# A change to a kernel

A Trainium2 kernel in raw Bass. Each change is traced through the code before it is run; then its result is given, and at the end why.

## The inputs

The reference program's inputs, by name, type and shape:

~~~text
x: float32 [32, 64, 512]
ctx_4096: float32 [32, 64, 512]
g_xattn: float32 [1]
g_ffn: float32 [1]
L0_xattn_Wq: float32 [4096, 512]
L0_xattn_Wk: float32 [1024, 512]
L0_xattn_Wv: float32 [1024, 512]
L0_xattn_Wd: float32 [512, 4096]
L0_ffn_qweight: int32 [512, 384]
L0_ffn_weight_scale: float32 [512, 1]
L0_ffn_weight_zero_point: float32 [512, 1]
L0_ffn_bias: float32 [512]
~~~

## The kernel

This version passes the check below. Parts that the changes do not touch are left out, as marked.

~~~python
from contextlib import ExitStack
import concourse.bass as bass
from concourse import mybir
F32 = mybir.dt.float32
F16 = mybir.dt.float16
I32 = mybir.dt.int32
ALU = mybir.AluOpType
ACT = mybir.ActivationFunctionType
AX = mybir.AxisListType
P = 128
B, S, D = 32, 64, 512
HEADS, GROUPS, DK = 32, 8, 128
HPG = HEADS // GROUPS
KC = D // P
TOKENS = B * S
BT = 512
BLOCKS = TOKENS // BT
TILES = BT // P
BPB = BT // S
PAIRS = HPG // 2
# ... lines 21 to 27 stand in the diff
Q_SCALE = 2.0 ** -15
K_SCALE = 2.0 ** -20
P_SCALE = 2.0 ** 10
AV_SCALE = 2.0 ** -10
SCORE_UNSCALE = 1.0 / (XN_SCALE * W_SCALE * Q_SCALE * W_SCALE * W_SCALE * K_SCALE) * DK ** -0.5
# ... lines 33 to 35 left out
RSQRT_MAGIC = 0x5F3759DF
def build(nc, x, ctxT, wqT, wkT, wvT, wdT, g_x, g_f, qw, w_scale, w_zero, bias, out):
    with ExitStack() as stack:
        def sb(name, shape, dt=F32):
            return stack.enter_context(nc.sbuf_tensor(name, shape, dt))
        def bank(name):
            return stack.enter_context(nc.psum_tensor(name, [P, BT], F32))
        def sem(name):
            return stack.enter_context(nc.semaphore(name))
        xacc = sb("xacc", [P, BLOCKS * TILES, D])
        xT = sb("xT", [P, 2, KC, TOKENS], F16)
        cT = sb("cT", [P, 2, KC, TOKENS], F16)
        raw_q = sb("raw_q", [P, HPG, KC, DK])
        raw_k = sb("raw_k", [P, KC, DK])
        raw_v = sb("raw_v", [P, KC, DK])
# ... lines 51 to 62 left out
        att = sb("att", [P, 2, HPG, BT], F16)
        shared = sb("shared", [P, 4096])
        c_raw = shared[:, :].rearrange("p (s n) -> p s n", s=2)
        ff_raw = shared[:, 0:1536].bitcast(I32).rearrange("p (c n) -> p c n", c=3)
        ff_w = shared[:, 1536:2560].bitcast(F16).rearrange("p (j n) -> p j n", j=4)
        ff_rows = shared[:, 2560:4096].rearrange("p (r n) -> p r n", r=3)
# ... lines 69 to 75 stand in the diff
        row_sum = sb("row_sum", [P, PAIRS, BPB])
        row_inv = sb("row_inv", [P, PAIRS, BPB])
        gates = sb("gates", [P, 2])
# ... lines 79 to 93 left out
        c_pow = sb("c_pow", [P, BLOCKS])
        c_inv = sb("c_inv", [P, BLOCKS])
        c_mul = sb("c_mul", [P, BLOCKS])
# ... lines 97 to 104 stand in the diff
        py = [bank("py0"), bank("py1")]
        av = [bank("av0"), bank("av1")]
        ps = bank("ps")
# ... lines 108 to 124 left out
        w_red_ok = sem("w_red_ok")
# ... lines 126 to 128 left out
        w_mul_ok = sem("w_mul_ok")
# ... lines 130 to 136 left out
        c_max_ok, c_red_ok, c_grd_ok, c_pow_ok, c_inv_ok, c_mul_ok = [
            sem(s) for s in ("c_max_ok", "c_red_ok", "c_grd_ok", "c_pow_ok", "c_inv_ok", "c_mul_ok")]
        c_hi, c_lo = sem("c_hi"), sem("c_lo")
# ... lines 140 to 145 stand in the diff
        xT_mm = sem("xT_mm")
        xT_ok = sem("xT_ok")
        q_mm, q_hi, q_lo = sem("q_mm"), sem("q_hi"), sem("q_lo")
        k_mm, k_hi, k_lo = sem("k_mm"), sem("k_hi"), sem("k_lo")
        v_mm, v_hi, v_lo = sem("v_mm"), sem("v_hi"), sem("v_lo")
# ... lines 151 to 160 left out
        av_mm, av_hi, av_lo = sem("av_mm"), sem("av_hi"), sem("av_lo")
        y_mm, y_ok = sem("y_mm"), sem("y_ok")
# ... lines 163 to 169 stand in the diff
                eng.wait_ge(s, count)
        def groups(eng, step):
            for tb in range(BLOCKS):
                step(0, tb, True, False)
            with eng.Fori(1, GROUPS - 1) as g:
                for tb in range(BLOCKS):
                    step(g, tb, False, False)
            for tb in range(BLOCKS):
                step(GROUPS - 1, tb, False, True)
# ... lines 179 to 185 stand in the diff
        @block.sync
        def _(sp):
            def load_x(tb):
                sp.dma_start(xacc[:, tb * TILES:(tb + 1) * TILES, :],
                             x[tb * TILES:(tb + 1) * TILES].rearrange("t p d -> p t d")).then_inc(x_ld[tb], 16)
            def load_ctx(tb):
                wait(sp, c_scaled, tb - 1)
                wait(sp, c_lo, 4 * (tb - 1))
                sp.dma_start(c_raw[:, tb % 2, :], ctxT[tb]).then_inc(c_ld[tb], 16)
            def load_q(g):
                sp.dma_start(raw_q[:, :, :, :], wqT[g].rearrange("p (h k n) -> p h k n", h=HPG, k=KC)).then_inc(wq_ld, 16)
            def load_kv(g):
                sp.dma_start(raw_k[:, :, :], wkT[g].rearrange("p (k n) -> p k n", k=KC)).then_inc(wkv_ld, 16)
                sp.dma_start(raw_v[:, :, :], wvT[g].rearrange("p (k n) -> p k n", k=KC)).then_inc(wkv_ld, 16)
            def load_d(g):
                sp.dma_start(raw_d[:, :, :], wdT[g].rearrange("p (h n) -> p h n", h=HPG)).then_inc(wd_ld, 16)
            def duplicate_v(m, par):
                sp.wait_ge(v_hi, m + 1)
                sp.wait_ge(v_lo, m + 1)
                for half in range(2):
# ... lines 206 to 220 stand in the diff
            duplicate_v(0, 0)
            load_ctx(2)
            def step(g, tb, first, last):
                _, tbm, m = following(g, tb)
                if first and tb == 1:
                    load_ctx(3)
# ... lines 227 to 261 left out
        def _(pool):
# ... lines 263 to 272 left out
            def reduce_ctx(tb):
                pool.wait_ge(c_max_ok, tb + 1)
                pool.partition_all_reduce(c_all[:, tb:tb + 1], c_max[:, tb:tb + 1], P,
                                          bass.bass_isa.ReduceOp.max).then_inc(c_red_ok, 1)
            def reduce_w(maxima, cols):
                pool.wait_ge(w_max_ok, maxima)
                pool.sem_inc(w_max_seen, 1)
# ... lines 280 to 357 stand in the diff
            def split_wd(g):
                wait(act, y_mm, 16 * g)
                for h in range(HPG):
                    act.activation(wd[:, HI, h, :], raw_d[:, h, :], ACT.Copy, scale=w_mul[:, 3:4]).then_inc(wd_hi, 1)
            def q_part(m, h):
                act.wait_ge(q_mm, 4 * m + h + 1)
                act.activation(q[:, HI, :, h, :], pa[h % 2][:, :].rearrange("p (b s) -> p b s", b=BPB), ACT.Copy,
                               scale=Q_SCALE).then_inc(q_hi, 1)
            def k_part(m):
                act.wait_ge(k_mm, m + 1)
                act.activation(k[:, HI, :], pa[0][:, :], ACT.Copy, scale=K_SCALE).then_inc(k_hi, 1)
            def v_part(m, par):
                act.wait_ge(v_mm, m + 1)
                wait(act, v_dup_ld[1 - par], 32 * (m + par))
                act.activation(v_nat[:, :, HI, :], pa[1][:, :].rearrange("p (t n) -> p t n", t=TILES), ACT.Copy,
                               scale=K_SCALE).then_inc(v_hi, 1)
            def ln_hi(t, summed):
                act.wait_ge(xn_ok, t + 1)
                wait(act, xT_mm, t - SLOTS + 1)
                act.activation(xh[:, t % SLOTS, HI, :], xn[:, t % SLOTS, :], ACT.Copy,
                               accum_out=x_sum[:, t - BLOCKS * TILES:t - BLOCKS * TILES + 1] if summed else None).then_inc(x_hi, 1)
            def ln_out(t):
                act.wait_ge(xT_mm, t + 1)
                at = t % (BLOCKS * TILES) * P
                act.copy(xT[:, :, :, at:at + P],
                         av[t % 2][:, :].bitcast(F16).rearrange("p (c k n) -> p c k n", c=2, k=KC)).then_inc(xT_ok, 1)
# ... lines 384 to 386 left out
            def p_part(n, p):
                act.wait_ge(norm_ok, 2 * n + p + 1)
                act.copy(pr[:, p, :, HI, :], sc[:, p, :, :]).then_inc(p_hi, 1)
# ... lines 390 to 393 left out
            def av_part(n, j):
                act.wait_ge(av_mm, 4 * n + j + 1)
                for bb in range(2):
                    at = (2 * j + bb) * S
                    last = act.activation(att[:, HI, :, at:at + S],
# ... lines 399 to 489 stand in the diff
                dve.wait_ge(red_ok, count)
                dve.tensor_scalar(guarded[:, cols], raw[:, cols], 1e-30, None, ALU.max).then_inc(grd_ok, 1)
                dve.wait_ge(grd_ok, count)
                dve.tensor_scalar(pow2[:, cols].bitcast(I32), guarded[:, cols].bitcast(I32), EXPONENT, None,
                                  ALU.bitwise_and).then_inc(pow_ok, 1)
                dve.wait_ge(pow_ok, count)
                dve.reciprocal(inverse[:, cols], pow2[:, cols]).then_inc(inv_ok_, 1)
                dve.wait_ge(inv_ok_, count)
                dve.tensor_scalar(factor[:, cols], inverse[:, cols], W_SCALE, None, ALU.mult).then_inc(mul_ok, 1)
            def ctx_max(tb):
                dve.wait_ge(c_ld[tb], 16)
                dve.tensor_reduce(c_max[:, tb:tb + 1], c_raw[:, tb % 2, :], AX.X, ALU.max,
                                  apply_absolute_value=True).then_inc(c_max_ok, 1)
            def ctx_scale(tb):
                power_of_two(c_all, c_grd, c_pow, c_inv, c_mul, slice(tb, tb + 1),
                             c_red_ok, c_grd_ok, c_pow_ok, c_inv_ok, c_mul_ok, tb + 1)
            def weight_max(g, which):
# ... lines 507 to 520 left out
            def weight_scale(g, cols, count):
                power_of_two(w_all, w_grd, w_pow, w_inv, w_mul, cols,
                             w_red_ok, w_grd_ok, w_pow_ok, w_inv_ok, w_mul_ok, count)
            def weight_products(g, count):
                for i in range(2):
                    dve.tensor_tensor(w_prod[:, i:i + 1], w_pow[:, 2 * i:2 * i + 1], w_pow[:, 2 * i + 1:2 * i + 2],
                                      ALU.mult).then_inc(w_prod_ok, 1)
                dve.wait_ge(w_mul_ok, count)
# ... lines 529 to 542 left out
            def split_wq(g, h):
                dve.wait_ge(wq_hi, 4 * g + h + 1)
                lo_part(wq[:, LO, h, :, :], raw_q[:, h, :, :], w_mul[:, 0:1], wq[:, HI, h, :, :], wq_lo)
            def split_wk(g):
                dve.wait_ge(wk_hi, g + 1)
                lo_part(wk[:, LO, :, :], raw_k[:, :, :], w_mul[:, 1:2], wk[:, HI, :, :], wk_lo)
            def split_wv(g):
                dve.wait_ge(wv_hi, g + 1)
                lo_part(wv[:, LO, :, :], raw_v[:, :, :], w_mul[:, 2:3], wv[:, HI, :, :], wv_lo)
# ... lines 552 to 555 left out
            def q_part(m, h):
                dve.wait_ge(q_hi, 4 * m + h + 1)
                lo_part(q[:, LO, :, h, :], pa[h % 2][:, :].rearrange("p (b s) -> p b s", b=BPB), Q_SCALE,
                        q[:, HI, :, h, :], q_lo)
            def k_part(m):
                dve.wait_ge(k_hi, m + 1)
                lo_part(k[:, LO, :], pa[0][:, :], K_SCALE, k[:, HI, :], k_lo)
            def v_part(m):
                dve.wait_ge(v_hi, m + 1)
                lo_part(v_nat[:, :, LO, :], pa[1][:, :].rearrange("p (t n) -> p t n", t=TILES), K_SCALE,
                        v_nat[:, :, HI, :], v_lo)
# ... lines 567 to 599 left out
            def y_part(n, tb, j):
                dve.wait_ge(y_mm, 4 * n + j + 1)
                t = tb * TILES + j
                dve.scalar_tensor_tensor(out=xacc[:, t, :], in0=py[j % 2][:, :], scalar=f_y[:, tb:tb + 1],
                                         in1=xacc[:, t, :], op0=ALU.mult, op1=ALU.add).then_inc(y_ok, 1)
            def ln_bn(tb, t, second):
                if second:
                    dve.wait_ge(y_ok, 4 * (BLOCKS * (GROUPS - 1) + tb) + t + 1)
# ... lines 608 to 611 left out
                dve.bn_stats(bn[:, t, :], xacc[:, tb * TILES + t, :]).then_inc(bn_ok, 1)
            def ln_stats(tb, second):
                call = tb + (BLOCKS if second else 0)
                for t in range(TILES):
# ... lines 616 to 647 stand in the diff
            def ffn_weights():
                dve.wait_ge(ff_ld, 64)
                for j, (word, shift) in enumerate(((0, 0), (0, 6), (1, 0), (2, 0))):
                    dve.tensor_scalar(xn[:, j % 2, :].bitcast(I32), ff_raw[:, word, :], shift, 63,
# ... lines 652 to 720 stand in the diff
                    unscale(g, slice(tb, tb + 1), 2 * (tb + 1))
# ... lines 722 to 727 stand in the diff
                normalise(n, 0)
                if ahead:
# ... lines 730 to 778 stand in the diff
                        if j < 2:
                            split_wq(g + 1, 2 * j)
                            split_wq(g + 1, 2 * j + 1)
                        elif j == 2:
                            split_wk(g + 1)
                            split_wv(g + 1)
                    if first and tb < 2 and j == 0:
# ... lines 786 to 805 stand in the diff
                for i in range(count):
                    for a, b in PASSES:
                        last = pe.matmul(out, stationary(a, i), moving(b, i),
                                         start=(i == 0 and (a, b) == PASSES[0]),
                                         stop=(i == count - 1 and (a, b) == PASSES[-1]))
                return last
            def q_unit(gm, tbm, m, h, in_first):
                pe.wait_ge(wq_hi, 4 * gm + h + 1)
                pe.wait_ge(wq_lo, 4 * gm + h + 1)
                if h == 0:
                    if in_first:
                        pe.wait_ge(xT_ok, TILES * (tbm + 1))
                    wait(pe, k_hi, m)
                    wait(pe, k_lo, m)
                elif h == 1:
                    wait(pe, v_hi, m)
                    wait(pe, v_lo, m)
# ... lines 823 to 825 left out
                product(pa[h % 2][:, :], lambda a, i: wq[:, a, h, i, :], lambda b, i: xT[:, b, i, toks(tbm)],
                        KC).then_inc(q_mm, 1)
            def k_unit(gm, tbm, m, in_first):
# ... lines 829 to 836 stand in the diff
                        KC).then_inc(k_mm, 1)
            def v_unit(gm, tbm, m, tiles):
# ... lines 839 to 894 left out
            def ln_transpose(t, av_before):
                pe.wait_ge(x_hi, t + 1)
                pe.wait_ge(x_lo, t + 1)
                wait(pe, xT_ok, t - 1)
                wait(pe, av_hi, av_before)
                wait(pe, av_lo, av_before)
                bank16 = av[t % 2][:, :].bitcast(F16)
                for c in (HI, LO):
                    for i in range(KC):
                        if t < BLOCKS * TILES:
                            part = xh[:, t % SLOTS, c, i * P:(i + 1) * P]
                        else:
                            part = xh[:, t % SLOTS, c, :].rearrange("p (i j) -> p j i", j=KC)[:, i, :]
# ... lines 908 to 923 stand in the diff
            for t in range(TILES):
# ... lines 925 to 932 stand in the diff
            ln_transpose(TILES + 3, 0)
            def step(g, tb, first, last):
                n = 4 * g + tb
# ... lines 936 to 991 stand in the diff
    from concourse.bass_utils import run_bass_kernel_spmd
    a = {name: np.asarray(v) for name, v in inputs.items()}
    laid = {
        "x": a["x"].reshape(BLOCKS * TILES, P, D),
        "ctxT": a["ctx_4096"].reshape(BLOCKS, BT, KC, P).transpose(0, 3, 2, 1).reshape(BLOCKS, P, KC * BT),
        "wqT": a["L0_xattn_Wq"].reshape(GROUPS, HPG, DK, KC, P).transpose(0, 4, 1, 3, 2).reshape(GROUPS, P, HPG * KC * DK),
# ... lines 998 to 1015 left out
~~~

## The check

Each version is built for the chip and then run in the instruction-level simulator with its race detector on. The run must end, and the outputs must be finite and agree with the reference within bounds. A version can fail by a data race, a semaphore race, a deadlock, NaN or inf, wrong values, a read of memory that it has not written, or a refusal by the build. The simulator fills memory that was never written with NaN and refuses most reads of bytes that still belong to an earlier tile.

## Change 1, to the kernel above

~~~diff
--- before.py
+++ after.py
@@ -21,7 +21,7 @@
 HI, LO = 0, 1
 PASSES = ((HI, HI), (HI, LO), (LO, HI))
 SLOTS = 3
-FFN_POOL_TILES = 2 * TILES
+FFN_POOL_TILES = BLOCKS * TILES - 1
 LN_EPS = 1e-5
 XN_SCALE = 2.0 ** 8
 W_SCALE = 2.0 ** 12
@@ -69,7 +69,7 @@
         ZERO_ROW, SCALE_ROW, BIAS_ROW = range(3)
         xn = sb("xn", [P, SLOTS, D])
         xh = sb("xh", [P, SLOTS, 2, D], F16)
-        xs = [raw_k[:, :, :].rearrange("p k n -> p (k n)"), raw_v[:, :, :].rearrange("p k n -> p (k n)")]
+        xs = [raw_q[:, i, :, :].rearrange("p k n -> p (k n)") for i in range(HPG)]
         ident = sb("ident", [P, P], F16)
         mask = sb("mask", [P, 1, S])
         row_max = sb("row_max", [P, PAIRS, BPB])
@@ -97,8 +97,10 @@
         bn = sb("bn", [P, TILES, 6])
         mv = sb("mv", [P, TILES, 2])
         var_e = sb("var_e", [P, TILES])
-        rs = sb("rs", [P, 5, TILES])
-        rs_t = sb("rs_t", [P, 2, TILES])
+        half_var = sb("half_var", [P, TILES])
+        rs_bits = sb("rs_bits", [P, TILES], I32)
+        rs = sb("rs", [P, 3, TILES])
+        rs_t = sb("rs_t", [P, TILES])
         rstd = sb("rstd", [P, TILES])
         x_sum = sb("x_sum", [P, BLOCKS * TILES])
         pa = [bank("pa0"), bank("pa1")]
@@ -140,6 +142,7 @@
         c_scaled = sem("c_scaled")
         bn_ok = sem("bn_ok")
         mv_ok = sem("mv_ok")
+        seed_ok = sem("seed_ok")
         rs_ok = sem("rs_ok")
         xn_ok = sem("xn_ok")
         x_hi, x_lo = sem("x_hi"), sem("x_lo")
@@ -163,7 +166,7 @@
         ffw_int, ffw_ok = sem("ffw_int"), sem("ffw_ok")
         row_ok = sem("row_ok")
         f_mm = sem("f_mm")
-        f_zero, f_scaled, xb_ok = sem("f_zero"), sem("f_scaled"), sem("xb_ok")
+        f_scaled, xb_ok, xr_ok = sem("f_scaled"), sem("xb_ok"), sem("xr_ok")
         out_pool, out_dve = sem("out_pool"), sem("out_dve")
         def wait(eng, s, count):
             if not isinstance(count, int) or count > 0:
@@ -179,7 +182,13 @@
         def following(g, tb):
             return (g, tb + 1, 4 * g + tb + 1) if tb + 1 < BLOCKS else (g + 1, 0, 4 * g + BLOCKS)
         def scales(g):
-            return g + 2
+            return g + 3
+        def ln_tiles(tb, first, last):
+            if first and tb < 2:
+                return (tb + 2) * TILES
+            return (BLOCKS + tb - 1) * TILES if last and tb > 0 else None
+        def ffn_bank(t):
+            return (py if t < TILES else pa)[t % 2]
         def toks(tb):
             return slice(tb * BT, (tb + 1) * BT)
         block = stack.enter_context(nc.Block())
@@ -206,15 +215,15 @@
                     for src in range(2):
                         sp.dma_start(v_dup[half * S:(half + 1) * S, par, src::2, :, :],
                                      v_nat[src * S:(src + 1) * S, :, :, :]).then_inc(v_dup_ld[par], 16)
-            load_q(0)
             for t in range(TILES):
                 sp.dma_start(xacc[:, t, :], x[t]).then_inc(x0_ld[t], 16)
+            load_q(0)
             load_kv(0)
+            load_ctx(0)
+            load_x(1)
             load_d(0)
             sp.dma_start(gates[:, 0:1], g_x.partition_broadcast(P)).then_inc(g_ld, 16)
             sp.dma_start(gates[:, 1:2], g_f.partition_broadcast(P)).then_inc(g_ld, 16)
-            load_ctx(0)
-            load_x(1)
             load_ctx(1)
             load_x(2)
             load_x(3)
@@ -280,78 +289,111 @@
                 pool.partition_all_reduce(w_all[:, cols], w_max[:, cols], P,
                                           bass.bass_isa.ReduceOp.max).then_inc(w_red_ok, 1)
             def ctx_lo(tb):
-                pool.wait_ge(c_hi, tb + 1)
-                pool.wait_ge(c_scaled, tb + 1)
                 for kc in range(KC):
+                    pool.wait_ge(c_scaled, KC * tb + kc + 1)
                     pool.tensor_tensor(cT[:, LO, kc, toks(tb)], c_raw[:, tb % 2, kc * BT:(kc + 1) * BT],
                                        cT[:, HI, kc, toks(tb)], ALU.subtract).then_inc(c_lo, 1)
             def ln_lo(t):
                 pool.wait_ge(x_hi, t + 1)
                 pool.tensor_tensor(xh[:, t % SLOTS, LO, :], xn[:, t % SLOTS, :], xh[:, t % SLOTS, HI, :],
                                    ALU.subtract).then_inc(x_lo, 1)
+            def ln_rstd(call):
+                pool.wait_ge(seed_ok, 4 * (call + 1))
+                count = 12 * call
+                def chained(ins):
+                    nonlocal count
+                    count += 1
+                    ins.then_inc(rs_ok, 1)
+                    pool.wait_ge(rs_ok, count)
+                for i in range(3):
+                    y = rs[:, i, :]
+                    chained(pool.tensor_tensor(rs_t[:, :], y, y, ALU.mult))
+                    chained(pool.tensor_tensor(rs_t[:, :], rs_t[:, :], half_var[:, :], ALU.mult))
+                    chained(pool.tensor_scalar(rs_t[:, :], rs_t[:, :], 1.5, 1.0 if i < 2 else XN_SCALE,
+                                               ALU.add, ALU.mult))
+                    chained(pool.tensor_tensor(rs[:, i + 1, :] if i < 2 else rstd[:, :], rs_t[:, :], y, ALU.mult))
+            def residual(t):
+                if t == 0:
+                    pool.wait_ge(row_ok, 3)
+                pool.wait_ge(xn_ok, BLOCKS * TILES + t + 1)
+                pool.tensor_tensor(xacc[:, t, :], xacc[:, t, :], ff_rows[:, BIAS_ROW, :], ALU.add).then_inc(xb_ok, 1)
+            def ffn_add(t):
+                pool.wait_ge(xr_ok, t + 1)
+                pool.wait_ge(f_scaled, t + 1)
+                pool.tensor_tensor(xacc[:, t, :], xacc[:, t, :], xs[t % HPG], ALU.add).then_inc(out_pool, 1)
             pool.wait_ge(const_ok, 3)
+            ln_rstd(0)
+            for t in range(2):
+                ln_lo(t)
+            pool.wait_ge(x_lo, 2)
             reduce_w(1, slice(0, 1))
             pool.wait_ge(w_red_ok, 1)
-            for t in range(3):
-                ln_lo(t)
-            pool.wait_ge(x_lo, 3)
-            reduce_w(4, slice(1, 4))
+            reduce_w(3, slice(1, 3))
             pool.wait_ge(w_red_ok, 2)
-            ln_lo(3)
-            pool.wait_ge(x_lo, 4)
             reduce_ctx(0)
             pool.wait_ge(c_red_ok, 1)
             ctx_lo(0)
-            for t in range(TILES, 2 * TILES):
-                ln_lo(t)
+            ln_rstd(1)
+            ln_lo(TILES)
+            ln_lo(TILES + 1)
+            pool.wait_ge(x_lo, TILES + 2)
+            reduce_w(4, slice(3, 4))
+            pool.wait_ge(w_red_ok, 3)
+            ln_lo(TILES + 2)
+            ln_lo(TILES + 3)
             pool.wait_ge(x_lo, 2 * TILES)
             reduce_ctx(1)
+            pool.wait_ge(c_red_ok, 2)
+            ln_rstd(2)
             def step(g, tb, first, last):
+                ln = ln_tiles(tb, first, last)
+                if last and ln is not None:
+                    ln_rstd(ln // TILES)
+                if ln is not None:
+                    ln_lo(ln)
+                    ln_lo(ln + 1)
                 if first and tb < 3:
-                    if tb > 0:
-                        pool.wait_ge(x_lo, (tb + 1) * TILES)
-                        reduce_ctx(tb + 1)
-                    pool.wait_ge(c_red_ok, tb + 2)
                     ctx_lo(tb + 1)
+                if ln is not None:
+                    ln_lo(ln + 2)
+                    ln_lo(ln + 3)
                 if first and tb < 2:
-                    for t in range(TILES):
-                        ln_lo((tb + 2) * TILES + t)
+                    pool.wait_ge(c_lo, KC * (tb + 2))
+                    pool.wait_ge(x_lo, ln + TILES)
+                    reduce_ctx(tb + 2)
+                    pool.wait_ge(c_red_ok, tb + 3)
+                if first and tb == 0:
+                    ln_rstd(3)
                 if not last and tb == 1:
-                    if first:
-                        pool.wait_ge(x_lo, BLOCKS * TILES)
                     reduce_w(4 * (g + 2), slice(0, 4))
-                if last and tb > 1:
-                    for t in range((tb - 2) * TILES, (tb - 1) * TILES):
-                        pool.wait_ge(xb_ok, t + 1)
-                        pool.wait_ge(f_scaled, t + 1)
-                        pool.tensor_tensor(xacc[:, t, :], xacc[:, t, :], xs[t % 2], ALU.add).then_inc(out_pool, 1)
                 if last and tb > 0:
-                    residual(tb - 1)
-            def residual(tb):
-                for t in range(tb * TILES, (tb + 1) * TILES):
-                    if t == 0:
-                        pool.wait_ge(row_ok, 3)
-                    pool.wait_ge(xn_ok, BLOCKS * TILES + t + 1)
-                    pool.tensor_tensor(xacc[:, t, :], xacc[:, t, :], ff_rows[:, BIAS_ROW, :],
-                                       ALU.add).then_inc(xb_ok, 1)
+                    for t in range((tb - 1) * TILES, tb * TILES):
+                        residual(t)
+                        if tb > 1:
+                            ffn_add(t - TILES)
             groups(pool, step)
-            residual(BLOCKS - 1)
+            ln_rstd(2 * BLOCKS - 1)
+            for t in range((BLOCKS - 1) * TILES, BLOCKS * TILES):
+                residual(t)
+                ffn_add(t - TILES)
+            for t in range((BLOCKS - 1) * TILES, FFN_POOL_TILES):
+                ffn_add(t)
         @block.scalar
         def _(act):
             def split_ctx(tb):
                 act.wait_ge(c_ld[tb], 16)
                 act.wait_ge(c_mul_ok, tb + 1)
-                act.activation(cT[:, HI, :, toks(tb)], c_raw[:, tb % 2, :].rearrange("p (k n) -> p k n", k=KC),
-                               ACT.Copy, scale=c_mul[:, tb:tb + 1]).then_inc(c_hi, 1)
-                act.activation(c_raw[:, tb % 2, :], c_raw[:, tb % 2, :], ACT.Copy,
-                               scale=c_mul[:, tb:tb + 1]).then_inc(c_scaled, 1)
+                for kc in range(KC):
+                    part = c_raw[:, tb % 2, kc * BT:(kc + 1) * BT]
+                    act.activation(cT[:, HI, kc, toks(tb)], part, ACT.Copy, scale=c_mul[:, tb:tb + 1]).then_inc(c_hi, 1)
+                    act.activation(part, part, ACT.Copy, scale=c_mul[:, tb:tb + 1]).then_inc(c_scaled, 1)
             def split_wq(g, h):
                 if h == 0:
                     act.wait_ge(w_mul_ok, scales(g) if not isinstance(g, int) or g > 0 else 1)
                 act.activation(wq[:, HI, h, :, :], raw_q[:, h, :, :], ACT.Copy,
                                scale=w_mul[:, 0:1]).then_inc(wq_hi, 1)
-            def split_wk(g):
-                act.wait_ge(w_mul_ok, scales(g))
+            def split_wk(g, count):
+                act.wait_ge(w_mul_ok, count)
                 act.activation(wk[:, HI, :, :], raw_k[:, :, :], ACT.Copy, scale=w_mul[:, 1:2]).then_inc(wk_hi, 1)
             def split_wv(g):
                 act.activation(wv[:, HI, :, :], raw_v[:, :, :], ACT.Copy, scale=w_mul[:, 2:3]).then_inc(wv_hi, 1)
@@ -399,91 +441,100 @@
                                           av[j % 2][:, bb * 256:(bb + 1) * 256].rearrange("p (h s) -> p h s", h=HPG),
                                           ACT.Copy, scale=AV_SCALE)
                 last.then_inc(av_hi, 1)
-            def next_weights(g, part):
-                if part == 0:
-                    for h in range(HPG):
-                        split_wq(g, h)
-                else:
-                    split_wk(g)
-                    split_wv(g)
-            def flow(t0, summed, i):
-                kind, t = ((ln_hi, 0), (ln_hi, 1), (ln_hi, 2), (ln_out, 0), (ln_hi, 3), (ln_out, 1), (ln_out, 2),
-                           (ln_out, 3))[i]
-                if kind is ln_hi:
-                    ln_hi(t0 + t, summed)
-                else:
-                    ln_out(t0 + t)
-            next_weights(0, 0)
-            for i in range(8):
-                flow(0, False, i)
+            for t in range(SLOTS):
+                ln_hi(t, False)
+            ln_out(0)
+            ln_out(1)
+            ln_hi(SLOTS, False)
+            split_wq(0, 0)
+            ln_out(2)
+            ln_out(3)
+            for h in range(1, HPG):
+                split_wq(0, h)
+            split_wk(0, 2)
+            split_wv(0)
+            q_part(0, 0)
+            split_ctx(0)
+            q_part(0, 1)
+            q_part(0, 2)
+            ln_hi(TILES, False)
+            ln_hi(TILES + 1, False)
+            q_part(0, 3)
+            ln_hi(TILES + 2, False)
+            ln_out(TILES)
+            ln_out(TILES + 1)
+            k_part(0)
+            ln_hi(TILES + 3, False)
+            ln_out(TILES + 2)
+            v_part(0, 0)
+            ln_out(TILES + 3)
             act.wait_ge(g_ld, 32)
             act.activation(tg[:, :], gates[:, :], ACT.Tanh).then_inc(tanh_ok, 1)
-            next_weights(0, 1)
-            split_ctx(0)
-            q_part(0, 0)
-            q_part(0, 1)
-            flow(TILES, False, 0)
-            flow(TILES, False, 1)
-            q_part(0, 2)
-            flow(TILES, False, 2)
-            flow(TILES, False, 3)
-            q_part(0, 3)
-            flow(TILES, False, 4)
-            flow(TILES, False, 5)
-            k_part(0)
-            flow(TILES, False, 6)
-            v_part(0, 0)
-            flow(TILES, False, 7)
             def step(g, tb, first, last):
                 n = 4 * g + tb
                 gm, tbm, m = following(g, tb)
                 ahead = not (last and tb == BLOCKS - 1)
                 reweigh = tb == 2 and not last
-                ln = (tb + 2) * TILES if first and tb < 2 else (BLOCKS + tb - 1) * TILES if last and tb > 0 else None
+                ln = ln_tiles(tb, first, last)
                 if first and tb < 3:
                     split_ctx(tb + 1)
                 if ahead:
                     q_part(m, 0)
                 exp(n, 0)
                 if tb == 0:
-                    if not first:
+                    if first:
+                        act.wait_ge(w_mul_ok, scales(0))
+                    else:
                         act.wait_ge(wd_ld, 16 * (g + 1))
                     split_wd(g)
+                if ln is not None:
+                    ln_hi(ln, last)
+                    ln_hi(ln + 1, last)
                 if ahead:
                     q_part(m, 1)
+                if ln is not None:
+                    ln_out(ln)
                 p_part(n, 0)
                 exp(n, 1)
+                if ln is not None:
+                    ln_out(ln + 1)
                 if ahead:
                     q_part(m, 2)
+                if ln is not None:
+                    ln_hi(ln + 2, last)
                 p_part(n, 1)
+                if ln is not None:
+                    ln_hi(ln + 3, last)
                 if ahead:
                     q_part(m, 3)
                 p_transposed(n, 0)
+                if ln is not None:
+                    ln_out(ln + 2)
                 if ahead:
                     k_part(m)
                 p_transposed(n, 1)
+                if ln is not None:
+                    ln_out(ln + 3)
                 av_part(n, 0)
-                if ln is not None:
-                    flow(ln, last, 0)
                 av_part(n, 1)
-                if ln is not None:
-                    flow(ln, last, 1)
                 if ahead:
                     v_part(m, tbm % 2)
-                if ln is not None:
-                    flow(ln, last, 2)
                 av_part(n, 2)
                 if reweigh:
-                    next_weights(g + 1, 0)
+                    for h in range(HPG):
+                        split_wq(g + 1, h)
                 av_part(n, 3)
                 if reweigh:
-                    next_weights(g + 1, 1)
-                if ln is not None:
-                    for i in range(3, 8):
-                        flow(ln, last, i)
+                    split_wk(g + 1, scales(g + 1))
+                    split_wv(g + 1)
             groups(act, step)
-            for i in range(8):
-                flow((2 * BLOCKS - 1) * TILES, True, i)
+            t0 = (2 * BLOCKS - 1) * TILES
+            for t in range(SLOTS):
+                ln_hi(t0 + t, True)
+            ln_out(t0)
+            ln_hi(t0 + SLOTS, True)
+            for t in range(1, TILES):
+                ln_out(t0 + t)
         @block.vector
         def _(dve):
             def power_of_two(raw, guarded, pow2, inverse, factor, cols, red_ok, grd_ok, pow_ok, inv_ok_, mul_ok, count):
@@ -616,32 +667,23 @@
                     dve.wait_ge(bn_ok, TILES * call + t + 1)
                     dve.bn_aggr(mv[:, t, :], bn[:, t, :]).then_inc(mv_ok, 1)
                 dve.wait_ge(mv_ok, TILES * (call + 1))
-                count = 13 * call
-                def chained(ins):
-                    nonlocal count
-                    count += 1
-                    ins.then_inc(rs_ok, 1)
-                    dve.wait_ge(rs_ok, count)
-                chained(dve.tensor_scalar(var_e[:, :], mv[:, :, 1], LN_EPS, None, ALU.add))
-                chained(dve.tensor_scalar(rs[:, 4, :].bitcast(I32), var_e[:, :].bitcast(I32), 1, None,
-                                          ALU.logical_shift_right))
-                chained(dve.tensor_scalar(rs[:, 0, :].bitcast(I32), rs[:, 4, :].bitcast(I32), -1.0, float(RSQRT_MAGIC),
-                                          ALU.mult, ALU.add))
-                for i in range(3):
-                    y = rs[:, i, :]
-                    chained(dve.tensor_tensor(rs_t[:, 0, :], y, y, ALU.mult))
-                    chained(dve.scalar_tensor_tensor(out=rs_t[:, 1, :], in0=rs_t[:, 0, :], scalar=-0.5, in1=var_e[:, :],
-                                                     op0=ALU.mult, op1=ALU.mult))
-                    chained(dve.scalar_tensor_tensor(out=rs[:, i + 1, :], in0=rs_t[:, 1, :], scalar=1.5, in1=y,
-                                                     op0=ALU.add, op1=ALU.mult))
-                chained(dve.tensor_scalar(rstd[:, :], rs[:, 3, :], XN_SCALE, None, ALU.mult))
+                dve.tensor_scalar(var_e[:, :], mv[:, :, 1], LN_EPS, None, ALU.add).then_inc(seed_ok, 1)
+                dve.tensor_scalar(half_var[:, :], mv[:, :, 1], LN_EPS, -0.5, ALU.add, ALU.mult).then_inc(seed_ok, 1)
+                dve.wait_ge(seed_ok, 4 * call + 2)
+                dve.tensor_scalar(rs_bits[:, :], var_e[:, :].bitcast(I32), 1, None,
+                                  ALU.logical_shift_right).then_inc(seed_ok, 1)
+                dve.wait_ge(seed_ok, 4 * call + 3)
+                dve.tensor_scalar(rs[:, 0, :].bitcast(I32), rs_bits[:, :], -1.0, float(RSQRT_MAGIC),
+                                  ALU.mult, ALU.add).then_inc(seed_ok, 1)
             def ln_norm(t):
+                dve.wait_ge(rs_ok, 12 * (t // TILES + 1))
                 wait(dve, x_lo, t - SLOTS + 1)
                 at = t % TILES
                 dve.tensor_scalar(xn[:, t % SLOTS, :], xacc[:, t % (BLOCKS * TILES), :], mv[:, at, 0:1],
                                   rstd[:, at:at + 1], ALU.subtract, ALU.mult).then_inc(xn_ok, 1)
             def ln_lo(t):
                 dve.wait_ge(x_hi, t + 1)
+                dve.wait_ge(x_lo, t)
                 dve.wait_ge(xn_ok, t + 1)
                 dve.tensor_tensor(xh[:, t % SLOTS, LO, :], xn[:, t % SLOTS, :], xh[:, t % SLOTS, HI, :],
                                   ALU.subtract).then_inc(x_lo, 1)
@@ -652,69 +694,75 @@
                                       ALU.logical_shift_right, ALU.bitwise_and).then_inc(ffw_int, 1)
                     dve.wait_ge(ffw_int, j + 1)
                     dve.tensor_copy(ff_w[:, j, :], xn[:, j % 2, :].bitcast(I32)).then_inc(ffw_ok, 1)
-                dve.tensor_scalar(ff_rows[:, ZERO_ROW, :], ff_rows[:, ZERO_ROW, :], -1.0, None,
-                                  ALU.mult).then_inc(row_ok, 1)
                 dve.tensor_scalar(ff_rows[:, SCALE_ROW, :], ff_rows[:, SCALE_ROW, :], tg[:, 1:2], 1.0 / XN_SCALE,
                                   ALU.mult, ALU.mult).then_inc(row_ok, 1)
                 dve.tensor_scalar(ff_rows[:, BIAS_ROW, :], ff_rows[:, BIAS_ROW, :], tg[:, 1:2], None,
                                   ALU.mult).then_inc(row_ok, 1)
+                dve.wait_ge(row_ok, 1)
+                dve.scalar_tensor_tensor(out=ff_rows[:, ZERO_ROW, :], in0=ff_rows[:, ZERO_ROW, :], scalar=-1.0,
+                                         in1=ff_rows[:, SCALE_ROW, :], op0=ALU.mult, op1=ALU.mult).then_inc(row_ok, 1)
+                dve.wait_ge(row_ok, 3)
+            def ffn_zero(t):
+                dve.wait_ge(xb_ok, t + 1)
+                dve.wait_ge(x_hi, BLOCKS * TILES + t + 1)
+                dve.scalar_tensor_tensor(out=xacc[:, t, :], in0=ff_rows[:, ZERO_ROW, :], scalar=x_sum[:, t:t + 1],
+                                         in1=xacc[:, t, :], op0=ALU.mult, op1=ALU.add).then_inc(xr_ok, 1)
             def ffn_scaled(t):
-                wait(dve, out_pool, min(t - 1, FFN_POOL_TILES))
+                wait(dve, out_pool, t - HPG + 1)
                 dve.wait_ge(f_mm, t + 1)
-                dve.scalar_tensor_tensor(out=xs[t % 2], in0=ff_rows[:, ZERO_ROW, :], scalar=x_sum[:, t:t + 1],
-                                         in1=py[t % 2][:, :], op0=ALU.mult, op1=ALU.add).then_inc(f_zero, 1)
-                dve.wait_ge(f_zero, t + 1)
-                dve.tensor_tensor(xs[t % 2], xs[t % 2], ff_rows[:, SCALE_ROW, :], ALU.mult).then_inc(f_scaled, 1)
-            def ffn_out(t):
-                ffn_scaled(t)
-                dve.wait_ge(f_scaled, t + 1)
-                dve.wait_ge(xb_ok, t + 1)
-                dve.tensor_tensor(xacc[:, t, :], xacc[:, t, :], xs[t % 2], ALU.add).then_inc(out_dve, 1)
-            weight_max(0, (0,))
-            ln_bn(0, 0, False)
-            ln_bn(0, 1, False)
-            weight_scale(0, slice(0, 1), 1)
-            ln_bn(0, 2, False)
-            ln_bn(0, 3, False)
+                dve.tensor_tensor(xs[t % HPG], ffn_bank(t)[:, :], ff_rows[:, SCALE_ROW, :], ALU.mult).then_inc(f_scaled, 1)
+            for t in range(TILES):
+                ln_bn(0, t, False)
             ln_stats(0, False)
             for t in range(SLOTS):
                 ln_norm(t)
+            weight_max(0, (0,))
+            ln_lo(2)
+            ln_norm(SLOTS)
+            weight_scale(0, slice(0, 1), 1)
+            ln_lo(3)
+            split_wq(0, 0)
             weight_max(0, (1, 2))
-            ln_norm(SLOTS)
-            split_wq(0, 0)
+            split_wq(0, 1)
+            split_wq(0, 2)
+            weight_scale(0, slice(1, 3), 2)
+            ctx_max(0)
+            q_part(0, 0)
+            split_wq(0, 3)
+            for t in range(2):
+                ln_bn(1, t, False)
+            ctx_scale(0)
+            q_part(0, 1)
+            for t in range(2, TILES):
+                ln_bn(1, t, False)
+            ln_stats(1, False)
+            split_wk(0)
+            q_part(0, 2)
+            split_wv(0)
+            ln_norm(TILES)
+            ln_norm(TILES + 1)
             weight_max(0, (3,))
-            ctx_max(0)
-            split_wq(0, 1)
-            weight_scale(0, slice(1, 4), 2)
-            weight_products(0, 2)
-            split_wq(0, 2)
-            split_wq(0, 3)
-            ctx_scale(0)
+            q_part(0, 3)
+            ln_norm(TILES + 2)
+            k_part(0)
+            ctx_max(1)
+            ln_norm(TILES + 3)
+            v_part(0)
+            weight_scale(0, slice(3, 4), 3)
+            weight_products(0, 3)
+            ctx_scale(1)
             for t in range(TILES):
-                ln_bn(1, t, False)
-            split_wk(0)
-            split_wv(0)
-            q_part(0, 0)
-            ln_stats(1, False)
-            q_part(0, 1)
-            for t in range(SLOTS):
-                ln_norm(TILES + t)
-            q_part(0, 2)
+                ln_bn(2, t, False)
+            ln_stats(2, False)
             dve.wait_ge(tanh_ok, 1)
             dve.tensor_scalar(tgy[:, :], tg[:, 0:1], Y_UNSCALE, None, ALU.mult).then_inc(tgy_ok, 1)
             dve.wait_ge(tgy_ok, 1)
-            q_part(0, 3)
-            ln_norm(TILES + SLOTS)
-            ctx_max(1)
-            k_part(0)
-            v_part(0)
-            ctx_scale(1)
             def step(g, tb, first, last):
                 n = 4 * g + tb
                 gm, tbm, m = following(g, tb)
                 ahead = not (last and tb == BLOCKS - 1)
                 reweigh = tb == 2 and not last
-                ln = (tb + 2) * TILES if first and tb < 2 else (BLOCKS + tb - 1) * TILES if last and tb > 0 else None
+                ln = ln_tiles(tb, first, last)
                 if first:
                     if tb == 0:
                         dve.wait_ge(const_ok, 3)
@@ -722,6 +770,9 @@
                 elif tb == 0:
                     unscale(g, slice(0, BLOCKS), 2 * BLOCKS + 2 * g)
                 scores(n, tb, 0)
+                if ln is not None:
+                    ln_norm(ln)
+                    ln_norm(ln + 1)
                 if ahead:
                     q_part(m, 0)
                 scores(n, tb, 1)
@@ -730,49 +781,41 @@
                     q_part(m, 1)
                 p_part(n, 0)
                 normalise(n, 1)
+                if ln is not None:
+                    ln_norm(ln + 2)
+                    ln_norm(ln + 3)
                 if ahead:
                     q_part(m, 2)
                 p_part(n, 1)
                 if reweigh:
                     weight_scale(g + 1, slice(0, 4), scales(g + 1))
                     weight_products(g + 1, scales(g + 1))
-                if last and tb > 1:
-                    for t in range((tb - 2) * TILES, (tb - 1) * TILES):
+                if last and tb == 2:
+                    for t in range(TILES):
                         ffn_scaled(t)
-                if ln is not None:
-                    for t in range(TILES):
-                        ln_bn(ln // TILES % BLOCKS, t, last)
                 if ahead:
                     q_part(m, 3)
                 if tb == 0:
                     split_wd(g)
                 if ahead:
                     k_part(m)
-                if ln is not None:
-                    ln_stats(ln // TILES % BLOCKS, last)
-                    for t in range(SLOTS):
-                        ln_norm(ln + t)
-                low = ln is not None and last
+                if last and tb == BLOCKS - 1:
+                    for t in range(TILES):
+                        ffn_scaled(TILES + t)
                 av_part(n, 0)
-                if low:
-                    ln_lo(ln)
                 av_part(n, 1)
-                if low:
-                    ln_lo(ln + 1)
                 if ahead:
                     v_part(m)
-                if low:
-                    ln_lo(ln + 2)
                 for j in range(TILES):
                     y_part(n, tb, j)
-                    if last and tb == BLOCKS - 1:
+                    if last:
                         ln_bn(tb, j, True)
                     if j < 2:
                         av_part(n, j + 2)
-                    if ln is not None and j == 0:
-                        ln_norm(ln + SLOTS)
-                    if low and j == 1:
-                        ln_lo(ln + 3)
+                    if first and tb == 0:
+                        ln_bn(3, j, False)
+                    if last and tb > 0:
+                        ffn_zero((tb - 1) * TILES + j)
                     if tb == 1 and not last:
                         weight_max(g + 1, ((0,), (1, 2), (3,), ())[j])
                     if reweigh:
@@ -786,20 +829,34 @@
                         ctx_max(tb + 2)
                 if first and tb < 2:
                     ctx_scale(tb + 2)
+                if first and tb == 0:
+                    ln_stats(3, False)
+                if last:
+                    ln_stats(tb, True)
                 if last and tb == 0:
                     ffn_weights()
             groups(dve, step)
-            ln_stats(BLOCKS - 1, True)
             t0 = (BLOCKS - 1) * TILES
+            ffn_scaled(t0 - TILES)
+            ffn_scaled(t0 - TILES + 1)
             for t in range(SLOTS):
                 ln_norm(BLOCKS * TILES + t0 + t)
+            ln_lo(BLOCKS * TILES + t0)
+            ln_norm(BLOCKS * TILES + t0 + SLOTS)
+            ffn_scaled(t0 - TILES + 2)
+            ln_lo(BLOCKS * TILES + t0 + 1)
+            ffn_scaled(t0 - TILES + 3)
+            ln_lo(BLOCKS * TILES + t0 + 2)
+            ffn_zero(t0)
+            ln_lo(BLOCKS * TILES + t0 + 3)
             for t in range(t0, t0 + TILES):
-                ln_lo(BLOCKS * TILES + t)
-                if t == t0:
-                    ln_norm(BLOCKS * TILES + t0 + SLOTS)
-                ffn_out(t - TILES)
-            for t in range(t0, t0 + TILES):
-                ffn_out(t)
+                if t > t0:
+                    ffn_zero(t)
+                ffn_scaled(t)
+            t = BLOCKS * TILES - 1
+            dve.wait_ge(xr_ok, t + 1)
+            dve.wait_ge(f_scaled, t + 1)
+            dve.tensor_tensor(xacc[:, t, :], xacc[:, t, :], xs[t % HPG], ALU.add).then_inc(out_dve, 1)
         @block.tensor
         def _(pe):
             def product(out, stationary, moving, count):
@@ -829,8 +886,8 @@
                 pe.wait_ge(wk_hi, gm + 1)
                 pe.wait_ge(wk_lo, gm + 1)
                 if in_first:
-                    pe.wait_ge(c_hi, tbm + 1)
-                    pe.wait_ge(c_lo, 4 * (tbm + 1))
+                    pe.wait_ge(c_hi, KC * (tbm + 1))
+                    pe.wait_ge(c_lo, KC * (tbm + 1))
                 pe.wait_ge(q_hi, 4 * m + 3)
                 pe.wait_ge(q_lo, 4 * m + 3)
                 product(pa[0][:, :], lambda a, i: wk[:, a, i, :], lambda b, i: cT[:, b, i, toks(tbm)],
@@ -908,16 +965,21 @@
                         at = (c * KC + i) * P
                         last = pe.transpose(bank16[:, at:at + P], part, ident[:, :])
                 last.then_inc(xT_mm, 1)
-            def ffn_unit(t, y_before):
+            def ffn_unit(t, n):
                 if t == 0:
                     pe.wait_ge(ffw_ok, 4)
                 pe.wait_ge(xT_ok, BLOCKS * TILES + t + 1)
-                if t % TILES < 2:
-                    pe.wait_ge(y_ok, y_before)
-                wait(pe, f_zero, t - 1)
+                if t == 0:
+                    pe.wait_ge(y_ok, 4 * n)
+                if t == TILES:
+                    pe.wait_ge(k_hi, n + 1)
+                    pe.wait_ge(k_lo, n + 1)
+                    pe.wait_ge(v_hi, n + 1)
+                    pe.wait_ge(v_lo, n + 1)
+                wait(pe, f_scaled, t - 1)
                 for i in range(KC):
                     for a in (HI, LO):
-                        last = pe.matmul(py[t % 2][:, :], xT[:, a, i, t * P:(t + 1) * P], ff_w[:, i, :],
+                        last = pe.matmul(ffn_bank(t)[:, :], xT[:, a, i, t * P:(t + 1) * P], ff_w[:, i, :],
                                          start=(i == 0 and a == HI), stop=(i == KC - 1 and a == LO))
                 last.then_inc(f_mm, 1)
             pe.wait_ge(const_ok, 1)
@@ -925,8 +987,8 @@
                 ln_transpose(t, 0)
             for h in range(HPG):
                 q_unit(0, 0, 0, h, True)
-                if h >= 2:
-                    ln_transpose(TILES + h - 2, 0)
+            ln_transpose(TILES, 0)
+            ln_transpose(TILES + 1, 0)
             k_unit(0, 0, 0, True)
             ln_transpose(TILES + 2, 0)
             v_unit(0, 0, 0, range(TILES))
@@ -936,56 +998,64 @@
                 gm, tbm, m = following(g, tb)
                 ahead = not (last and tb == BLOCKS - 1)
                 in_first = first and tbm > 0
-                ln = (tb + 2) * TILES if first and tb < 2 else (BLOCKS + tb - 1) * TILES if last and tb > 0 else None
-                ffn = last and tb > 1
+                ln = ln_tiles(tb, first, last)
+                final = last and tb == BLOCKS - 1
                 score_unit(n, 0)
+                if final:
+                    ffn_unit(TILES, n)
                 if ahead:
                     q_unit(gm, tbm, m, 0, in_first)
                 score_unit(n, 1)
+                if final:
+                    ffn_unit(TILES + 1, n)
+                    ffn_unit(TILES + 2, n)
                 if ahead:
                     q_unit(gm, tbm, m, 1, in_first)
+                if ln is not None:
+                    ln_transpose(ln, 4 * n)
+                    ln_transpose(ln + 1, 4 * n)
+                if ahead:
                     q_unit(gm, tbm, m, 2, in_first)
-                if ffn:
+                if last and tb == 2:
                     for t in range(TILES):
-                        ffn_unit((tb - 2) * TILES + t, 4 * n)
+                        ffn_unit(t, n)
                 if ahead:
                     q_unit(gm, tbm, m, 3, in_first)
                 p_transpose(n, 0)
+                if final:
+                    ffn_unit(TILES + 3, n)
                 if ahead:
                     k_unit(gm, tbm, m, in_first)
+                if ln is not None:
+                    ln_transpose(ln + 2, 4 * n)
                 p_transpose(n, 1)
+                if ln is not None:
+                    ln_transpose(ln + 3, 4 * n)
                 if ahead:
                     v_unit(gm, tbm, m, range(TILES // 2))
-                if first and tb < 3:
-                    pe.wait_ge(xT_ok, (tb + 2) * TILES if tb < 2 else BLOCKS * TILES)
-                elif last and tb > 1:
-                    pe.wait_ge(xT_ok, (BLOCKS + tb - 1) * TILES)
+                if first and n == 0:
+                    pe.wait_ge(xT_ok, 3 * TILES)
+                elif ln is not None:
+                    pe.wait_ge(xT_ok, ln + TILES)
                 av_unit(n, tb % 2, 0)
                 av_unit(n, tb % 2, 1)
                 if ahead:
                     v_unit(gm, tbm, m, range(TILES // 2, TILES))
-                if ffn:
-                    pe.wait_ge(f_zero, (tb - 1) * TILES)
+                if last and tb == 2:
+                    pe.wait_ge(f_scaled, TILES)
                 y_unit(g, n, 0)
                 av_unit(n, tb % 2, 2)
                 y_unit(g, n, 1)
                 av_unit(n, tb % 2, 3)
-                if ln is not None:
-                    ln_transpose(ln, 4 * n + 4)
                 y_unit(g, n, 2)
-                if ln is not None:
-                    ln_transpose(ln + 1, 4 * n + 4)
                 y_unit(g, n, 3)
-                if ln is not None:
-                    ln_transpose(ln + 2, 4 * n + 4)
-                    ln_transpose(ln + 3, 4 * n + 4)
             groups(pe, step)
-            ffn_unit((BLOCKS - 2) * TILES, 4 * BLOCKS * GROUPS)
+            n = BLOCKS * GROUPS
+            for t in range((BLOCKS - 2) * TILES, (BLOCKS - 1) * TILES):
+                ffn_unit(t, n)
             for t in range((BLOCKS - 1) * TILES, BLOCKS * TILES):
-                ffn_unit(t - TILES + 1, 4 * BLOCKS * GROUPS)
-                ln_transpose(BLOCKS * TILES + t, 4 * BLOCKS * GROUPS)
-            for t in range((BLOCKS - 1) * TILES + 1, BLOCKS * TILES):
-                ffn_unit(t, 4 * BLOCKS * GROUPS)
+                ln_transpose(BLOCKS * TILES + t, 4 * n)
+                ffn_unit(t, n)
 def kernel(**inputs):
     import numpy as np
     import concourse.bacc as bacc
~~~

### Trace

1. The hunks in order.
 - FFN_POOL_TILES becomes 15 (BLOCKS=4, TILES=4).
 - `xs` becomes four slices of `raw_q`. `half_var` and `rs_bits` are new, and `rs` and `rs_t` shrink.
 - `seed_ok` and `xr_ok` are new, and `f_zero` goes. `scales(g)` is g+3. `ln_tiles` and `ffn_bank` are new (py for t<4, pa after).
 - SP: prologue loads are reordered.
 - Pool: `c_scaled` is counted per kc, `ln_rstd` is new, and `residual`/`ffn_add` are per tile.
 - ACT: split_ctx runs per kc, the prologue is new, and `ln_hi`/`ln_out` move earlier in a step.
 - DVE: seeds only, `ffn_zero`, `ffn_scaled`, and a new prologue, step and tail.
 - PE: k_unit counts, `ffn_unit(t, n)`, and moved ln_transpose and ffn_unit calls.

2. Context counts. ACT gives four `c_hi` and four `c_scaled` per block, and k_unit waits `c_hi >= KC*(tbm+1)`. SP still has `wait(sp, c_scaled, tb - 1)`. Does load_ctx(2) overwrite c_raw slot 0 too early? It also waits `c_lo` 4, and the fourth ctx_lo waited `KC * tb + kc + 1` = 4. That closes it; load_ctx(3) with c_lo 8 is alike.

3. rstd across DVE and Pool. ln_stats(call) raises seed_ok to 4*(call+1). Pool does three rounds of four chained ops, so rs_ok reaches 12*(call+1), which is what ln_norm waits for. Could ln_stats(1) overwrite half_var while Pool reads it? DVE has already passed ln_norm(0) with rs_ok 12. Call 3 follows ln_norm(8) with rs_ok 36; call 7 follows ln_norm(24) with rs_ok 84. Pool rewrites rstd only after the next seeds, which DVE issues behind the previous norms on a queue the Trainium skill's PSUM page calls strict FIFO. The arithmetic is y*(1.5 - 0.5*v*y*y), with XN_SCALE folded into the third round. Operands are SBUF only, which is legal on Pool.

4. x_lo has two incrementers. Pool gives 1 and 2; DVE ln_lo(2) waits x_lo 2 and ln_lo(3) waits 3. Pool ln_lo(4) waits x_hi 5, which follows DVE ln_norm(4), issued after ln_lo(3). In the tail, tiles 28 to 31 are all DVE, each with `dve.wait_ge(x_lo, t)`. No two increments compete.

5. Prologue progress. ACT ln_hi(3) needs xn_ok 4 and xT_mm 1. DVE ln_norm(3) needs x_lo 1. DVE ln_lo(3) needs x_hi 4, and ACT reaches that after ln_out(1). Weight reductions number three, with w_mul_ok 1, 2, 3; split_wk(0, 2) and scales(0)=3 match, and group 1 expects 4. ACT split_ctx(0) needs c_mul_ok 1; before it DVE needs only q_part(0,0) and wq_hi 4, both already issued by ACT. ln_hi(6) needs xn_ok 7, after DVE q_part(0,3), whose ACT half precedes ln_hi(6). This runs.

6. First group, step 0, ln=8. PE transposes 8 and 9 after q_unit 1. ACT issues ln_hi(8), ln_hi(9), q_part(1,1), ln_out(8): the same order. Transpose 10 comes after k_unit; ACT ln_out(10) stands before k_part(m), but transpose 10 needs only xT_ok 9, x_hi 11, x_lo 11 and av counts. PE then waits xT_ok 12 before av_unit, and ACT issues ln_out(11) before av_part(0,0). av banks are guarded by av_hi and av_lo at 4*n. Closed.

7. Last group, tb=2, n=30, ln=20. PE runs transposes 20 and 21 and q_unit 2, then ffn_unit(0..3). ffn_unit(2) waits f_scaled 1. DVE reaches ffn_scaled(0) after p_part(n,1). ACT needs ln_out(20), ln_out(21), exp(n,1), q_part(m,2), ln_hi(22) and p_part(n,1) for that; PE has issued all its share already. ln_norm(23) needs x_lo 21, from Pool ln_lo(20). It runs, and f_scaled ends at 4.

8. Last group, tb=3, n=31: `final` is true and ln=24. PE order is:
 `score_unit(n, 0)`, `ffn_unit(TILES, n)`, `score_unit(n, 1)`, `ffn_unit(TILES + 1, n)`, `ffn_unit(TILES + 2, n)`, then `ln_transpose(ln, 4 * n)`.
 - ffn_unit(4): `wait(pe, f_scaled, t - 1)` = 3, met; k and v counts are 32, met from block 31.
 - ffn_unit(5): f_scaled 4, met.
 - ffn_unit(6): f_scaled 5. Who gives the fifth?
 The fifth is DVE ffn_scaled(4), which stands under `if last and tb == BLOCKS - 1`, after scores(n,1), p_part(n,0), normalise(n,1) and p_part(n,1).

9. Can DVE get there? The ACT order in this step, with `ahead` false, is exp(31,0), ln_hi(24), ln_hi(25), `ln_out(ln)`, `p_part(n, 0)`, `exp(n, 1)`. ln_out(24) has `act.wait_ge(xT_mm, t + 1)` = 25. Only ln_transpose increments xT_mm, once per tile; tiles 0 to 23 give 24. Tile 24's transpose stands behind ffn_unit(6) on PE. ACT therefore stops before p_part(31,0) and exp(31,1).
 DVE normalise(31,1) normalises what exp(31,1) produces, and DVE p_part(31,0) forms the low half from the high half that ACT p_part(31,0) writes. Their bodies are left out, but both consume data that the stopped ACT calls produce, and both precede ffn_scaled(4).
 The cycle is PE ffn_unit(6) → DVE ffn_scaled(4) → ACT p_part/exp → ACT ln_out(24) → PE ln_transpose(24). Could PE pass its own wait? The Trainium skill's TensorE page lets only weight loads run ahead, while matmuls keep program order, and the wait stands in the PE stream. Nothing else increments f_scaled.

10. Remaining places. raw_q as xs: last read for group 7's weights at g=6, tb=2; DVE's own read waited wq_hi, so its later write is ordered behind ACT's read, provided SP loads nothing further (those lines are left out). ffn_scaled(4) waits out_pool 1, from Pool ffn_add(0) at tb=2, whose xr_ok 1 came at tb=1. The tail order closes by count: ffn_unit(12) needs f_scaled 11, and ffn_scaled(10) comes before DVE ln_lo(29); ffn_scaled(12) needs out_pool 9, from Pool ffn_add(8) after residual(12). DVE's final tile waits xr_ok 16 and f_scaled 16. The output stores are left out. None of this tail is reached.

11. Weighing. Steps 2 to 7 show no earlier fault. The cycle of steps 8 and 9 holds on every schedule: a third FFN product stands ahead of transpose 24, with two pa banks and an evacuation that DVE reaches only later. The expected first failure is a hang in the last step of the last group.

Verdict before the run: it deadlocks (chance of passing: 4 in 100).

### Result

The version deadlocked.

~~~text
DeadlockException: Deadlock detected!
simulate(): machine quiescent with 32 timeline(s) still parked — deadlock:
  core 0 I-1399: parked on SemWait { wait: SyncWait { sync_type: semaphore, id: 158, ant_name: Some("xT_mm"), wait_mode: sem_ge_imm, wait_value: Some(25), wait_reg: None }, receive_overhead_ns: 8 }
  core 0 I-213: parked on SemWait { wait: SyncWait { sync_type: semaphore, id: 193, ant_name: Some("out_pool"), wait_mode: sem_ge_imm, wait_value: Some(5), wait_reg: None }, receive_overhead_ns: 0 }
  core 0 I-2765: parked on SemWait { wait: SyncWait { sync_type: semaphore, id: 177, ant_name: Some("p_hi"), wait_mode: sem_ge_imm, wait_value: Some(63), wait_reg: None }, receive_overhead_ns: 7 }
  core 0 I-587: parked on SemWait { wait: SyncWait { sync_type: semaphore, id: 156, ant_name: Some("x_hi"), wait_mode: sem_ge_imm, wait_value: Some(27), wait_reg: None }, receive_overhead_ns: 35 }
[cut]
~~~

## Trying a fix

Steps 8 and 9 found it: ACT's ln_out(24) parks on xT_mm 25, so DVE's p_part(31,0) lacks p_hi 63 and ffn_scaled(4) never comes. ffn_unit(TILES + 2, n) must follow transposes 24 and 25; p_transpose(n, 0) precedes it harmlessly.

~~~diff
--- before.py
+++ after.py
@@ -1009,5 +1009,4 @@
                 if final:
                     ffn_unit(TILES + 1, n)
-                    ffn_unit(TILES + 2, n)
                 if ahead:
                     q_unit(gm, tbm, m, 1, in_first)
@@ -1024,4 +1023,5 @@
                 p_transpose(n, 0)
                 if final:
+                    ffn_unit(TILES + 2, n)
                     ffn_unit(TILES + 3, n)
                 if ahead:
~~~

With transposes 24 and 25 issued, ACT reaches both p_part calls and DVE reaches ffn_scaled(4) and ffn_scaled(5). These give the f_scaled counts 5 and 6 that products 6 and 7 await, and DVE then takes both before av_part. Order of products, pa banks and counts is unchanged; out_pool 4 dates from tb=2. The tail counts close on recounting. The remaining risk is a race or wrong value in the tail that the hang hid, or in left-out loads and stores. Chance of passing: 85 in 100.

The patched version passed the check.

The pass confirms that the hang is gone and that the tail it hid passes the check; the patched version was not run on a chip. The patch cures the cycle. It gives up the early place of `ffn_unit(TILES + 2, n)`, while products 4 and 5 stay ahead of the transposes. By the printed order, straight after `ln_transpose(ln + 1, 4 * n)` would do too; that was not run. The try gives `p_hi` 63 to DVE's p_part(31,0), whose wait is left out, so that reading is only likely.

## Why change 1 failed

A wait cannot be met by an increment that depends on later instructions of the same stream. The rule comes from the code's in-order streams. Before the change, a step's `ln_transpose` calls and ACT's `ln_out` calls came late, after both `p_part` calls, so no evacuation of an FFN product waited on a transpose of its own step. A chip would hang too (not run); the TensorE page lets only weight loads run ahead.

The trace in hindsight. The forecast of a deadlock was right, and steps 8 and 9 decided it. The message bears out the stop at ACT's ln_out(24). PE's wait for f_scaled 5 is not among its printed lines; it is read from the code, and the pass after moving only that product supports it.

Step 9 rested on left-out bodies of normalise and DVE p_part; the printed p_hi count supports it. Step 3 leaned on queue order for rstd. Step 10 left SP's later loads into raw_q and the stores open; the pass of the patched version speaks for both in the simulator only. No second fault showed.

To carry over. When products that use two alternating banks are moved ahead of a transpose on PE, check for the third product that its bank's evacuation on DVE does not itself wait, through ACT's order, on that transpose.
